# A change to a kernel

A Trainium2 kernel in raw Bass. Each change is traced through the code before it is run; then its result is given, and at the end why.

## The inputs

The reference program's inputs, by name, type and shape:

~~~text
x: float32 [3125, 128]
src: int32 [53125]
dst: int32 [53125]
edge_attr_32: float32 [53125, 32]
L0_gnn_W: float32 [128, 128]
L0_gnn_att: float32 [256]
L0_gnn_bias: float32 [128]
L1_gnn_Wq: float32 [128, 128]
L1_gnn_bq: float32 [128]
L1_gnn_Wk: float32 [128, 128]
L1_gnn_bk: float32 [128]
L1_gnn_Wv: float32 [128, 128]
L1_gnn_bv: float32 [128]
L1_gnn_We: float32 [32, 8]
L1_gnn_be: float32 [8]
L1_gnn_Wo: float32 [128, 128]
L1_gnn_bo: float32 [128]
L1_gnn_gamma: float32 [128]
L1_gnn_beta: float32 [128]
~~~

## The kernel

This version passes the check below. Parts that the changes do not touch are left out, as marked.

~~~python
from contextlib import ExitStack
import concourse.bass as bass
from concourse import mybir
F32 = mybir.dt.float32
BF16 = mybir.dt.bfloat16
I32 = mybir.dt.int32
ALU = mybir.AluOpType
ACT = mybir.ActivationFunctionType
AX = mybir.AxisListType
NODES, EDGES, F, ED, H = 3125, 53125, 128, 32, 8
DH = F // H
P = 128
BN = 125
BLOCKS = NODES // BN
TILES = -(-EDGES // P)
FULL = EDGES // P
REST = EDGES - FULL * P
GV = P // H
GROUPS = -(-(TILES + BLOCKS - 1) // GV)
VISITS = GROUPS * GV
USED = TILES + BLOCKS - 1
LASTQ = -(-(USED - (GROUPS - 1) * GV) // (P // 32))
QUARTERS = 4 * (GROUPS - 1) + LASTQ
SUMMED = QUARTERS * 4
UNROLL = 3
QV = 4
VP = 112
VK = VISITS // VP
GK = VP // GV
SLOT = DH + 2
W0 = F + H
W1 = 2 * F
ROW = 2 * P + 2
ATTR_C = 16
AG = -(-TILES // ATTR_C)
PAD_DST = 4000
BIG = float(2 ** 100)
LOW = -BIG
SLOPE = 0.2
CHUNKS = [(s, min(3, BLOCKS - s)) for s in range(0, BLOCKS, 3)]
PAIRS = -(-BLOCKS // 2)
FOURS = -(-BLOCKS // 4)
NORM_CHUNKS = 3
KV_BEHIND = 3
FAR = 10000.0
NODE_PARTS = [(0, 112), (112, BN)]
BATCHES = [(0, 3), (3, 6), (6, 8), (8, 11), (11, 14), (14, 16)]
BATCH_OF = [b for b, (lo, hi) in enumerate(BATCHES) for _ in range(lo, hi)]
NB = len(BATCHES)
QUARTER_BATCHES = [BATCH_OF[QV * j + QV - 1] + 1 for j in range(4)]
NS = NB - 2
SUM_SIGNALS = NS * (GROUPS - 1) + QUARTER_BATCHES[LASTQ - 1]
X_PARTS = [(0, 1), (1, 3), (3, 6), (6, len(CHUNKS))]
class Signal:
    def __init__(self, s, base):
        self.s, self.base = s, base
def gnn_kernel(nc, x, src, dst, edge_attr, w0, att, bias0, wq, bq, wk, bk, wv, bv, we, be, wo, bo, gamma,
               beta, out):
    ctx = ExitStack()
    def sb(name, shape, dt=F32):
        return ctx.enter_context(nc.sbuf_tensor(name, shape, dt))
    def sem(name):
        return ctx.enter_context(nc.semaphore(name))
    def wait(eng, s, value):
        if not isinstance(value, int) or value > 0:
            if isinstance(s, Signal):
                eng.wait_ge(s.s, s.base + value)
            else:
                eng.wait_ge(s, value)
    with ctx:
        edge_rows = nc.dram_tensor("edge_rows", (TILES + 1, ROW), I32, kind="Internal").ap()
        bias_rows = nc.dram_tensor("bias_rows", (TILES + 1, P * H), F32, kind="Internal").ap()
        attr_tail = nc.dram_tensor("attr_tail", (AG * ATTR_C, ED), F32, kind="Internal").ap()
        lid_rows = nc.dram_tensor("lid_rows", (VISITS, P), BF16, kind="Internal").ap()
        table0 = nc.dram_tensor("table0", (NODES, W0), F32, kind="Internal").ap()
        table1 = nc.dram_tensor("table1", (NODES, W1), F32, kind="Internal").ap()
# ... lines 77 to 87 left out
        G = sb("G", [P, UNROLL, GV, W1])
# ... lines 89 to 98 left out
        S = sb("S", [P, UNROLL, GV, BN])
        ST_ = sb("ST", [P, GV, P])
        ST = ST_[0:BN, :, :]
        ST_b = ST_[0:BN, :, :].rearrange("p v e -> p (v e)").bitcast(BF16)[:, 0:GV * P].rearrange("p (v e) -> p v e", v=GV)
        PV = sb("PV", [P, GV, H, SLOT])
# ... lines 104 to 144 left out
        FR = sb("FR", [P, 2, P])
        RH = sb("RH", [P, 2, GV])
        D = sb("D", [H, UNROLL, 2, GV + 1])
        CCM = sb("CCM", [P, 2, GV])
        CC = sb("CC", [P, 2])
        FF = sb("FF", [P, P])
        MM = sb("MM", [P, P])
        DD = sb("DD", [P, 2, P])
        EP = sb("EP", [P, 2, P])
        PS = sb("PS", [P, P])
        DF = sb("DF", [H, 2])
        R8 = sb("R8", [H, H])
        OHF = sb("OHF", [H, BN])
        AL = sb("AL", [BN, H])
# ... lines 159 to 176 left out
        FL = sb("FL", [TILES // QV, 2, QV])
# ... lines 178 to 183 left out
        WA = sb("WA", [P, F + 2 * H])
# ... lines 185 to 196 left out
        bank = [ctx.enter_context(nc.psum_tensor(f"bank{i}", [P, 512], F32)) for i in range(8)]
# ... lines 198 to 200 left out
        sT = bank[6]
# ... lines 202 to 229 left out
        NODE_SEMS = ("halves", "xc", "std", "inverse", "scales", "hn", "hT_ps", "hT", "feat", "feat_out", "feat_done")
        LOOP_SEMS = dict(S_ready=QUARTERS, distances=QUARTERS, t_done=2 * GROUPS - 1, st_ready=QUARTERS, expanded=8, qk_done=0,
# ... lines 232 to 240 left out
            def __init__(self, n):
                self.sem = {k: sem(f"{k}_{n}") for k in NODE_SEMS} | loop_sem
                self.base = {k: (n == 1) * v for k, v in LOOP_SEMS.items()}
            def __getitem__(self, k):
                return Signal(self.sem[k], self.base.get(k, 0))
        L = [Layer(0), Layer(1)]
# ... lines 247 to 249 left out
        NODE_SEMS = NODE_SEMS[:6]
        F_ = Layer("f")
        block = ctx.enter_context(nc.Block())
        def quarters(g):
            return 0 if g < 0 or g >= GROUPS else LASTQ if g == GROUPS - 1 else 4
        def gathered(n, u, j, i):
            rounds = sum(j < quarters(g) for g in range(u, GROUPS, UNROLL))
            return 16 * QV * (i + 1 + n * rounds)
        def sums_done(r, p):
            if r == GROUPS - 1:
                return NS * r + p + 1
            return 0 if r < 0 else NS * r + max(p - 1, 1)
        def wait_expanded(eng, n, g, j):
            if g < 2:
                wait(eng, L[n]["expanded"], 4 * g + j + 1)
            else:
                wait(eng, L[n]["mm_done"], sums_done(g - 2, (2, 3 if n else 2, 4, 4)[j]))
        def transposed(n, g, j):
            return 2 * g + 1 + j // 2 + (n if g or j > 2 else 0)
        def sums_bank(p):
            return ms[p % 2]
        def node_bank(k):
            return (ex + ms)[k % 4]
        def run_groups(step, behind=2):
            for g in range(GROUPS + behind):
                step(g, g % UNROLL, g // UNROLL, quarters(g), 0 < g <= GROUPS, quarters(g - 2))
        def has_attr(g, new):
            return new > 0 and not (isinstance(g, int) and g >= AG)
        def attr_done(q):
            return min(q + 1, AG) if isinstance(q, int) else q + 1
        @block.sync
        def _(sp):
            x_v = x.rearrange("(b p) f -> p b f", p=BN)
            def load_x(k):
                b0, b1 = CHUNKS[X_PARTS[k][0]][0], sum(CHUNKS[X_PARTS[k][1] - 1])
                for lo, hi in NODE_PARTS:
                    sp.dma_start(xs[lo:hi, b0:b1, :], x_v[lo:hi, b0:b1, :]).then_inc(s_x[k], 16)
# ... lines 287 to 295 left out
            def table_rows(n):
                b0, nb = CHUNKS[n]
                wait(sp, L[0]["feat_out"], n + 1)
                for lo, hi in NODE_PARTS:
                    sp.dma_start(table0_v[lo:hi, b0:b0 + nb, :], h0[lo:hi, b0:b0 + nb, :]).then_inc(s_tab[0], 16)
# ... lines 301 to 313 left out
            def load_ids(g, u):
                wait(sp, L[0]["t_done"], transposed(0, g - UNROLL, 3))
                sp.dma_start(lid_ring[32 * u:32 * u + 1, :],
                             lid_rows.rearrange("v e -> (v e)")[bass.ds(g * (GV * P), GV * P)].rearrange("(a c) -> a c", a=1)
                             ).then_inc(s_lid[u], 16)
# ... lines 319 to 321 left out
            sp.wait_ge(s_penfree, -(-GROUPS // 3))
            def step(g, u, i, new, mid, old):
                if not (isinstance(g, int) and g < UNROLL):
                    load_ids(g, u)
                if g % UNROLL or not has_attr(g, new):
                    return
                ng = min(UNROLL, AG - g)
                wait(sp, a_T, g)
                to = attr_in[:, 0:ng, :].rearrange("p u f -> p (u f)")
                for lo, hi in ((0, 112), (112, 127)):
                    sp.dma_start(to[lo:hi, :],
                                 bass.AP(tensor=edge_attr.tensor, offset=lo * TILES * ED + g * (ATTR_C * ED),
                                         ap=[[TILES * ED, hi - lo], [1, ng * ATTR_C * ED]])).then_inc(s_attr, 16)
                sp.dma_start(to[127:128, :], bass.AP(tensor=attr_tail.tensor, offset=g * (ATTR_C * ED),
                                                     ap=[[ng * ATTR_C * ED, 1], [1, ng * ATTR_C * ED]])).then_inc(s_attr, 16)
# ... lines 337 to 358 left out
        def _(pool):
            n = [0]
            Rep4 = Rep.rearrange("p r (v h) -> p r v h", h=H)
            def then(ins):
                n[0] += 1
                ins.then_inc(s_pool, 1)
                pool.wait_ge(s_pool, n[0])
# ... lines 366 to 401 left out
            for k, b in enumerate((bias0, bq, bk, bv, bo, gamma, beta)):
                pool.dma_start(rowv[:, k, :], b.rearrange("(a f) -> a f", a=1).to_broadcast([BN, F])).then_inc(s_r, 16)
            pool.dma_start(be_r[:, :], be.rearrange("(a f) -> a f", a=1).to_broadcast([P, H])).then_inc(s_r, 16)
            pool.wait_ge(s_v, 1)
            for c in range(QV):
# ... lines 407 to 409 left out
            def space(width):
                wait(pool, s_space, spaces[0])
                pool.memset(pad_flat[0:1, 0:width], 0).then_inc(s_space, 1)
                spaces[0] += 1
            def gathers(n, table, w):
                s = L[n]
                for g in range(GROUPS):
                    u = g % UNROLL
                    for j in range(quarters(g)):
                        if n == 1 and g == UNROLL - 1 and j == 0:
                            pool.wait_ge(s_ebt, VK * H)
                        wait(pool, s["pv_ready"], 4 * (g - UNROLL) + j + 1)
                        for v in range(QV * j, QV * j + QV):
                            space(300)
# ... lines 424 to 431 left out
            pool.wait_ge(s_bz, 16)
            wait(pool, L[0]["pv_ready"], 4 * (GROUPS - 1))
            for k in range(VK):
                pool.indirect_dma_start(bias_v[:, k, :, :].rearrange("p e h -> p (e h)"), None, bias_rows,
# ... lines 436 to 441 left out
        def _(act):
# ... lines 443 to 463 left out
            def spread(s, c):
                wait(act, s["xc"], c + 1)
                b0, nb = CHUNKS[c]
                act.activation(st[:, 4, b0:b0 + nb], mv[:, b0:b0 + nb, 1], ACT.Sqrt, bias=eps[:, 0:1]).then_inc(s.sem["std"], 1)
            def normalised(s, c, to, source, func):
                wait(act, s["scales"], c + 1)
                b0, nb = CHUNKS[c]
                for b in range(b0, b0 + nb):
                    last = act.activation(to[:, b, :], source[:, b, :], func, bias=st[:, 1, b:b + 1], scale=st[:, 5, b:b + 1])
                last.then_inc(s.sem["hn"], 1)
            def features0(n):
                b0, nb = CHUNKS[n]
                wait(act, L[0]["feat"], n + 1)
                got = ex[n % 2][0:BN, 0:nb * (F + 2 * H)].rearrange("p (b f) -> p b f", b=nb)
                act.activation(h0[:, b0:b0 + nb, :], got[:, :, 0:W0], ACT.Copy).then_inc(L[0].sem["feat_out"], 1)
                act.activation(nd[:, b0:b0 + nb, 0:H], got[:, :, W0:W0 + H], ACT.Copy).then_inc(L[0].sem["feat_done"], 1)
# ... lines 480 to 507 left out
            def layer(n):
                s = L[n]
                pen_f = pen[:, :, :].rearrange("p g e -> p (g e)")
                def one_hot(g, u, j):
                    wait(act, s["mm_done"], sums_done(g - UNROLL, QUARTER_BATCHES[j] - 1))
                    for v in range(QV * j, QV * j + QV):
                        last = act.activation(S[:, u, v, :], iota_n[:, 0:BN], ACT.Abs,
                                              bias=lid[:, bass.ds(g * GV + v, 1)], scale=-1.0)
                    last.then_inc(s.sem["distances"], 1)
                    wait(act, s["distances"], 4 * g + j + 1)
                    act.activation(S[:, u, QV * j:QV * j + QV, :], S[:, u, QV * j:QV * j + QV, :], ACT.Relu,
                                   bias=ones[:, 0:1], scale=-1.0).then_inc(s.sem["S_ready"], 1)
                def evac(g, j):
                    if j == 2 and g:
                        wait(act, s["hop2"], g)
                    else:
                        wait(act, s["t_done"], transposed(1, g, j))
                    wait_expanded(act, 1, g - 1, j)
                    act.activation(ST[:, QV * j:QV * j + QV, :], tp[j % 2][0:BN, :].rearrange("p (v e) -> p v e", v=QV),
                                   ACT.Copy).then_inc(s.sem["st_ready"], 1)
                def step(g, u, i, new, mid, old):
                    q = g - 1
                    k = 2 - n
                    following = (g + 1) % UNROLL
                    if mid and n == 0:
                        wait(act, s["scoreT"], q + 1)
                        wait(act, s["dd_ready"], q)
                        act.activation(esT[:, :], sT[:, P:2 * P], ACT.Copy).then_inc(s.sem["esT_ready"], 1)
                    if n == 0:
                        for j in range(new):
                            one_hot(g, u, j)
                    elif new:
                        if g == 0:
                            one_hot(g, u, 0)
                            one_hot(g, u, 1)
                            evac(g, 0)
                            evac(g, 1)
                        for j in range(2, new):
                            one_hot(g, u, j)
                        for j in range(2, new):
                            evac(g, j)
                    if mid:
                        wait(act, s["dd_ready"], q + 1)
                        wait(act, s["al_mm"], q)
                        act.activation(EP[:, 0:k, :], DD[:, 0:k, :], ACT.Exp).then_inc(s.sem["p_ready"], 1)
                    if n and quarters(g + 1):
                        one_hot(g + 1, following, 0)
                    if n == 0 and mid and q < AG:
                        wait(act, a_mm, q + 1)
                        act.activation(eb_nat[:, bass.ds(q * (ATTR_C * H), ATTR_C * H)], sm[:, 256:256 + ATTR_C * H],
                                       ACT.Copy).then_inc(a_out, 1)
                    if new:
                        if n == 0 and has_attr(g, new):
                            wait(act, a_T, g + 1)
                            wait(act, a_mm, g)
                            act.activation(attrT[:, :], tp[0][:, :], ACT.Copy).then_inc(a_Te, 1)
                    if mid:
                        wait(act, s["al_mm"], q + 1)
                        wait(act, s["rescaled"], q)
                        act.activation(AL[:, :], sm[0:BN, 128:128 + H], ACT.Exp).then_inc(s.sem["al_ready"], 1)
                    if new:
                        wait(act, s["m_done"], g - UNROLL + 1)
                        if n == 0:
                            wait(act, s["ps_ready"], g - UNROLL + 1)
                        act.activation(pcur[:, u, :], pen_f[:, bass.ds(g * (P + 1), P + 1)], ACT.Copy).then_inc(s.sem["pcur_ready"], 1)
                    if n and quarters(g + 1):
                        one_hot(g + 1, following, 1)
                    if mid:
                        wait(act, s["al_mm"], q + 1)
                        wait(act, s["mm_done"], sums_done(q - 1, NB - 1))
                        act.activation(PV[:, :, :, DH:DH + k].rearrange("p v h k -> p (v h) k"),
                                       sT[:, 2 * P:(2 + k) * P].rearrange("p (k c) -> p c k", k=k), ACT.Copy).then_inc(s.sem["pcols"], 1)
                    for j in range(min(quarters(g + 1), 2) if n else 0):
                        evac(g + 1, j)
# ... lines 582 to 585 left out
            def keys_values(p):
                nb = min(2, BLOCKS - 2 * p)
                wait(act, L[1]["feat"], 2 * p + nb)
                act.activation(kv[:, 2 * p:2 * p + nb, :], node_bank(p)[0:BN, 0:nb * 2 * F].rearrange("p (b f) -> p b f", b=nb),
                               ACT.Copy).then_inc(s_kvb, 1)
# ... lines 591 to 609 left out
            def msgs_transposed(n):
                act.wait_ge(s_fT, n + 1)
                wait(act, s_fo, n - 1)
                nb = CHUNKS[n][1]
                act.activation(HT[:, n % 2, 0:nb * BN], tp[n % 2][:, 0:nb * BN], ACT.Copy).then_inc(s_fTe, 1)
# ... lines 615 to 622 left out
        def _(pe):
# ... lines 624 to 631 left out
            def transposes(s, n, b0, nb):
                wait(pe, s["hn"], n + 1)
                wait(pe, s["hT"], n - 1)
                for k in range(nb):
                    last = pe.transpose(tp[n % 2][:, k * BN:k * BN + BN], hn[:, b0 + k, :], ident[0:BN, 0:BN])
                last.then_inc(s.sem["hT_ps"], 1)
            wait(pe, s_wc, 2)
            def features(n):
                wait(pe, L[0]["hT"], n + 1)
                wait(pe, L[0]["feat_out"], n - 1)
                wait(pe, L[0]["feat_done"], n - 1)
                for k in range(CHUNKS[n][1]):
                    last = pe.matmul(ex[n % 2][0:BN, k * (F + 2 * H):(k + 1) * (F + 2 * H)], HT[:, n % 2, k * BN:k * BN + BN],
                                     WA[:, :], start=True, stop=True)
                last.then_inc(L[0].sem["feat"], 1)
# ... lines 647 to 681 left out
            def layer(n):
# ... lines 683 to 685 left out
                def spread_ids(g, u, i, j):
                    if j == 0:
                        pe.wait_ge(s_lid[u], 16 * (i + 1))
                    wait(pe, s["st_ready"], 4 * g + j - 1)
                    if j == 0:
                        wait(pe, a_Te, attr_done(g - 1))
                    last = pe.matmul(tp[j % 2][0:BN, :], ones_b[32 * u:32 * u + 1, :],
                                     lid_ring[32 * u:32 * u + 1, j * QV * P:(j + 1) * QV * P], start=True, stop=True)
                    if j % 2:
                        last.then_inc(s.sem["t_done"], 1)
                def one_hot_T(g, u, j):
                    wait(pe, s["S_ready"], 4 * g + j + 1)
                    wait(pe, s["st_ready"], 4 * g + j - 1)
                    for k in range(QV):
                        last = pe.transpose(tp[j % 2][0:BN, k * P:k * P + P], S[:, u, QV * j + k, :], ident[:, :])
                    if j % 2 or (j == 2 and g == 0):
                        last.then_inc(s.sem["t_done"], 1)
# ... lines 703 to 718 left out
                def sums(g, u, p):
                    r, ur = g - 2, (u + 1) % UNROLL
                    lo, hi = BATCHES[p]
                    if p == 0:
                        wait(pe, s["pcols"], r + 1)
                    wait(pe, s["pv_ready"], 4 * r + (hi - 1) // QV + 1)
                    wait(pe, s["acc_added"], GV * (r if p >= 2 else r - 1) + BATCHES[p - 2][1])
                    for v in range(lo, hi):
                        at = (v - lo) * H * SLOT
# ... lines 728 to 730 left out
                    if p > 1 or r == GROUPS - 1:
                        last.then_inc(s.sem["mm_done"], 1)
                def step(g, u, i, new, mid, old):
                    q = g - 1
                    if new and n == 0:
                        spread_ids(g, u, i, 0)
                        spread_ids(g, u, i, 1)
                    if mid:
                        wait(pe, s["scores_ready"], q + 1)
                        wait(pe, s["pcols"], q)
                        wait(pe, s["dd_ready"], q)
                        if n == 0:
                            wait(pe, s["es_ready"], q + 1)
                            wait(pe, s["esT_ready"], q)
                            pe.transpose(sT[:, P:2 * P], es[:, 1, :, :].rearrange("p v h -> p (v h)"), ident[:, :])
                        pe.transpose(sT[:, 0:P], sc[:, :, :].rearrange("p v h -> p (v h)"), ident[:, :]).then_inc(s.sem["scoreT"], 1)
                    if new:
                        pe.load(regs, offs[1 if n else 2][:, bass.ds(g * GV, GV)])
# ... lines 749 to 808 left out
                    if mid:
# ... lines 810 to 815 left out
                        if n == 0:
                            wait(pe, a_out, attr_done(q))
                        pe.matmul(sm[0:BN, 128:128 + H], OHF[:, :], R8[:, :], start=True, stop=True).then_inc(s.sem["al_mm"], 1)
                    if 3 * old > 10:
                        sums(g, u, 5)
# ... lines 821 to 827 left out
            def keys_values(n):
                b0, nb = CHUNKS[n]
                wait(pe, L[1]["hT"], n + 1)
                for b in range(b0, b0 + nb):
                    if b % 2 == 0:
                        wait(pe, s_kvb, b // 2 - 3)
                    to = node_bank(b // 2)[0:BN, (b % 2) * 2 * F:(b % 2 + 1) * 2 * F]
                    pe.matmul(to, HT_all[:, b * BN:b * BN + BN], Wqkv[:, F:3 * F], start=True, stop=False)
                    pe.matmul(to, ones_b[0:96, :], bias3[:, :], start=False, stop=True).then_inc(L[1].sem["feat"], 1)
# ... lines 837 to 858 left out
            def projected(n):
                b0, nb = CHUNKS[n]
                pe.wait_ge(s_fTe, n + 1)
                wait(pe, s_fh, n - 1)
                for k in range(nb):
                    last = pe.matmul(ex[n % 2][0:BN, k * F:k * F + F], HT[:, n % 2, k * BN:k * BN + BN], Wo[:, :],
                                     start=True, stop=True)
                last.then_inc(s_fo, 1)
# ... lines 867 to 876 left out
        def _(ve):
            n_v = [0]
            def then(ins):
                n_v[0] += 1
                ins.then_inc(s_v, 1)
                ve.wait_ge(s_v, n_v[0])
# ... lines 883 to 913 left out
            def visits_by_cut(to, limit, cut, op):
                then(ve.tensor_tensor(cmpb[:, VK * to:VK * to + VK, :], cut.unsqueeze(1).to_broadcast([VP, VK, nb_]),
                                      limit.unsqueeze(2).to_broadcast([VP, VK, nb_]), op))
            visits_by_cut(0, vstat[:, 0, :], visit, ALU.is_le)
            then(ve.tensor_reduce(vstat[:, 1, :], cmpb[:, 0:VK, :], AX.X, ALU.add))
# ... lines 919 to 922 left out
            for k in range(2):
                ve.tensor_scalar(attblk[:, k * H:k * H + H], headmask[:, :], attc[:, k:k + 1], None, op0=ALU.mult).then_inc(s_v, 1)
            n_v[0] += 2
            ve.wait_ge(s_v, n_v[0])
            ve.sem_inc(s_watt, 1)
            def halves_of(s, c, source):
                b0, nb = CHUNKS[c]
                for b in range(b0, b0 + nb):
                    last = ve.bn_stats(halves[:, b, :], source[:, b, :])
                last.then_inc(s.sem["halves"], 1)
            def moments(s, c):
                wait(ve, s["halves"], c + 1)
                b0, nb = CHUNKS[c]
                for b in range(b0, b0 + nb):
                    last = ve.bn_aggr(mv[:, b, :], halves[:, b, :])
                last.then_inc(s.sem["xc"], 1)
            def inverses(s, c):
                wait(ve, s["std"], c + 1)
                b0, nb = CHUNKS[c]
                ve.reciprocal(st[:, 5, b0:b0 + nb], st[:, 4, b0:b0 + nb]).then_inc(s.sem["inverse"], 1)
            def shifts(s, c):
                wait(ve, s["inverse"], c + 1)
                b0, nb = CHUNKS[c]
                ve.scalar_tensor_tensor(st[:, 1, b0:b0 + nb], mv[:, b0:b0 + nb, 0], -1.0, st[:, 5, b0:b0 + nb],
                                        op0=ALU.mult, op1=ALU.mult).then_inc(s.sem["scales"], 1)
            def transposed0(n):
                wait(ve, L[0]["hT_ps"], n + 1)
                wait(ve, L[0]["feat"], n - 1)
                nb = CHUNKS[n][1]
                ve.tensor_copy(HT[:, n % 2, 0:nb * BN], tp[n % 2][:, 0:nb * BN]).then_inc(L[0].sem["hT"], 1)
            def visit_blocks():
                then(ve.tensor_scalar(vstat[:, 3, :], vstat[:, 2, :], float(TILES), None, op0=ALU.min))
                then(ve.tensor_scalar(vstat[:, 4, :], vstat[:, 3, :], FAR, None, op0=ALU.subtract))
                visits_by_cut(1, vstat[:, 3, :], first_in, ALU.is_le)
                visits_by_cut(2, vstat[:, 4, :], tile, ALU.is_lt)
                ve.tensor_reduce(vstat[:, 5, :], cmpb[:, VK:2 * VK, :], AX.X, ALU.add).then_inc(s_v, 1)
                n_v[0] += 1
                then(ve.tensor_reduce(vstat[:, 6, :], cmpb[:, 2 * VK:3 * VK, :], AX.X, ALU.add))
                then(ve.tensor_tensor(vstat[:, 1, :], vstat[:, 1, :], vstat[:, 5, :], ALU.add))
                then(ve.tensor_tensor(vstat[:, 1, :], vstat[:, 1, :], vstat[:, 6, :], ALU.subtract))
                then(ve.tensor_scalar(vstat[:, 5, :], vstat[:, 1, :], float(BLOCKS - 1), None, op0=ALU.min))
                then(ve.tensor_scalar(vstat[:, 6, :], vstat[:, 5, :], float(BN), None, op0=ALU.mult))
            def visit_rows():
                ve.wait_ge(s_rows, 16 * VK)
# ... lines 967 to 971 left out
                then(ve.tensor_tensor(lid_v[:, :, :], rows_f[:, :, P + 1:2 * P + 1],
                                      vstat[:, 6, :].unsqueeze(2).to_broadcast([VP, VK, P]), ALU.subtract))
                then(ve.tensor_copy(chain_b[:, :, :, :].rearrange("p m k h -> p (m k) h"),
                                    vstat[:, 7:9, :].rearrange("p m k -> p (m k)").unsqueeze(2).to_broadcast([VP, 2 * VK, H])))
                ve.sem_inc(s_vlid, 1)
                ve.tensor_copy(lid_b, lid_v[:, :, :]).then_inc(s_lidb, 1)
# ... lines 978 to 995 left out
            wait(ve, L[0]["feat_done"], len(CHUNKS))
            then(ve.tensor_tensor(nst[:, 0, :, :], h0[:, :, F:W0], nd[:, :, 0:H], ALU.add))
            ve.scalar_tensor_tensor(nd[:, :, H:2 * H], nst[:, 0, :, :], SLOPE, nst[:, 0, :, :], op0=ALU.mult,
                                    op1=ALU.max).then_inc(s_v, 1)
            n_v[0] += 1
            ve.wait_ge(s_v, n_v[0])
            then(ve.tensor_copy(nd3[:, :, 0, :], nd[:, :, :]))
            then(ve.tensor_tensor(nd[:, :, :], nd[:, :, :], nd3[:, :, 0, :], ALU.subtract))
            then(ve.tensor_copy(nd3[:, :, 1, :], nd[:, :, :]))
            then(ve.tensor_tensor(nd[:, :, :], nd[:, :, :], nd3[:, :, 1, :], ALU.subtract))
            ve.tensor_copy(nd3[:, :, 2, :], nd[:, :, :]).then_inc(L[0].sem["feat_done"], 1)
            ve.wait_ge(s_w, 16 * 4)
            ve.wait_ge(s_r, 16 * 12)
            ve.tensor_reduce(Hsel[:, :], ident[:, :].rearrange("p (v h) -> p h v", h=H), AX.X, ALU.add).then_inc(s_v, 1)
            ve.tensor_scalar(Wqkv[:, 0:F], Wqkv[:, 0:F], DH ** -0.5, None, op0=ALU.mult).then_inc(s_v, 1)
            n_v[0] += 2
            then(ve.tensor_scalar(rowv[:, 1, :], rowv[:, 1, :], DH ** -0.5, None, op0=ALU.mult))
            for c in range(-(-GROUPS // 3)):
                ng = min(3, GROUPS - 3 * c)
                ve.wait_ge(s_pene, c + 1)
                d = prod[:, c % 2, 0:ng * (P + 2)].rearrange("p (g e) -> p g e", g=ng)
                ve.tensor_tensor(pen[:, 3 * c:3 * c + ng, :], d[:, :, 0:P + 1], d[:, :, 1:P + 2], ALU.subtract).then_inc(s_penfree, 1)
            ve.wait_ge(s_penfree, -(-GROUPS // 3))
            ve.wait_ge(s_vte, 8)
            ve.wait_ge(s_bz, 16)
            def bias_parts():
                kv_rows = rowv[0:96, 2:4, :].rearrange("p k f -> p (k f)")
                wait(ve, a_mm, AG)
                then(ve.memset(bias3, 0.0))
                then(ve.tensor_copy(bias_hi, kv_rows))
                ve.tensor_copy(bias3[0:1, :], bias_hi[0:1, :]).then_inc(s_v, 1)
                n_v[0] += 1
                then(ve.tensor_tensor(bias_rest, kv_rows, bias_hi, ALU.subtract))
                then(ve.tensor_copy(bias_hi, bias_rest))
                ve.tensor_copy(bias3[32:33, :], bias_hi[32:33, :]).then_inc(s_v, 1)
                n_v[0] += 1
                then(ve.tensor_tensor(bias_rest, bias_rest, bias_hi, ALU.subtract))
                ve.tensor_copy(bias3[64:65, :], bias_rest[64:65, :]).then_inc(s_bias3, 1)
            def layer(n):
                s = L[n]
                k = 2 - n
                acc_f = acc[:, :, :].rearrange("p b f -> p (b f)")
                def step(g, u, i, new, mid, old):
                    q, r = g - 1, g - 2
                    uq, ur = (u + 2) % UNROLL, (u + 1) % UNROLL
                    score = sT[:, 0:P] if n else smax[:, :]
                    p0 = pcur[:, uq, 0:P]
                    p1 = pcur[:, uq, 1:P + 1]
                    d, e = D[:, uq, :, :], D[:, u, :, :]
                    off = []
                    def load_offsets(k):
                        if old:
                            half = regs[k * GV // 2:(k + 1) * GV // 2]
                            ve.load(half, offs[0][:, bass.ds(r * GV + k * (GV // 2), GV // 2)])
                            off.extend(ve.snap(x, min_val=0, max_val=(BLOCKS - 1) * H * SLOT) for x in half)
                    def node_rows(j):
                        if j >= new or n == 1:
                            return
                        wait(ve, s["t_done"], transposed(0, g, j))
                        wait_expanded(ve, 0, g - 1, j)
                        ve.tensor_scalar(ST_b[:, QV * j:QV * j + QV, :],
                                         tp[j % 2][0:BN, :].rearrange("p (v e) -> p v e", v=QV), node, None,
                                         op0=ALU.is_equal).then_inc(s.sem["st_ready"], 1)
                    def qk_product(j):
                        if j >= new or n == 0:
                            return
                        ve.wait_ge(s_gath[u][j], gathered(n, u, j, i))
                        wait_expanded(ve, 1, g, j)
                        wait(ve, s["score_parts"], 4 * g + j - 1)
                        ve.tensor_tensor(prod[:, j % 2, :].rearrange("p (v f) -> p v f", v=QV),
                                         ex[j % 2][:, :].rearrange("p (v f) -> p v f", v=QV),
                                         G[:, u, QV * j:QV * j + QV, 0:F], ALU.mult).then_inc(s.sem["qk_done"], 1)
                    def qk_sum(j):
                        if j >= new or n == 0:
                            return
                        wait(ve, s["qk_done"], 4 * g + j + 1)
                        wait(ve, s["scores_ready"], g)
                        ve.tensor_reduce(raw[:, QV * j:QV * j + QV, :].rearrange("p v h -> p (v h)"),
                                         prod[:, j % 2, :].rearrange("p (c d) -> p c d", d=DH), AX.X,
                                         ALU.add).then_inc(s.sem["score_parts"], 1)
                    def part_sum(half):
                        if n == 1 or 2 * half >= new:
                            return
                        wait_expanded(ve, 0, g, 2 * half + 1)
                        wait(ve, s["scoreT"], g)
                        wait(ve, s["score_parts"], g)
                        last = ve.tensor_reduce(es[:, :, 8 * half:8 * half + 8, :].rearrange("p k v h -> p v k h"),
                                                ex[half][:, 0:8 * 6 * H].rearrange("p (v t k h) -> p v k h t", v=8, t=3, k=2),
                                                AX.X, ALU.add)
                        if 2 * half + 2 >= new:
                            last.then_inc(s.sem["es_ready"], 1)
                    def add_rows():
                        if not mid or (isinstance(g, int) and q >= BLOCKS):
                            return
                        for to, row in ((xs, 0),) if n == 0 else ((hn, 4), (xs, 6)):
                            block = to[:, :, :].rearrange("p b f -> p (b f)")[:, bass.ds(q * F, F)]
                            last = ve.tensor_tensor(block, block, rowv[:, row, :], ALU.add)
                        if q == BLOCKS - 1:
                            last.then_inc(s.sem["rows_added"], 1)
                    def score_sum():
                        if not new or n == 1:
                            return
                        for j in range(new):
                            ve.wait_ge(s_gath[u][j], gathered(n, u, j, i))
                        wait(ve, s["es_ready"], g + 1)
                        wait(ve, s["scores_ready"], g)
                        ve.tensor_tensor(raw[:, :, :], es[:, 0, :, :],
                                         G[:, u, :, F:W0], ALU.add).then_inc(s.sem["score_parts"], 1)
                    def scores():
                        if not new:
                            return
                        wait(ve, s["score_parts"], 4 * g + new if n else g + 1)
                        wait(ve, s["scoreT"], g)
                        if n == 0:
                            ve.scalar_tensor_tensor(sc[:, :, :], raw[:, :, :], SLOPE, raw[:, :, :], op0=ALU.mult,
                                                    op1=ALU.max).then_inc(s.sem["scores_ready"], 1)
                        else:
                            ve.tensor_tensor(sc[:, :, :].rearrange("p v h -> p (v h)"), raw[:, :, :].rearrange("p v h -> p (v h)"),
                                             ebias[:, :, :].rearrange("p v h -> p (v h)")[:, bass.ds(g * P, P)],
                                             ALU.add).then_inc(s.sem["scores_ready"], 1)
                    def loop_max():
                        if not mid or n == 1:
                            return
                        wait(ve, s["scoreT"], q + 1)
                        wait(ve, s["esT_ready"], q + 1)
                        wait(ve, s["f_done"], q)
                        ve.tensor_tensor(smax[:, :], sT[:, 0:P], esT[:, :], ALU.max).then_inc(s.sem["smax_ready"], 1)
                    def edge_scans():
                        if not mid:
                            return
                        wait(ve, s["pcur_ready"], q + 1)
                        if n == 0:
                            wait(ve, s["smax_ready"], q + 1)
                        else:
                            wait(ve, s["scoreT"], q + 1)
                        wait(ve, s["rh_ready"], q)
                        ve.tensor_tensor_scan(FR[:, 0, :], p0, score, LOW, ALU.add, ALU.max)
                        ve.tensor_tensor_scan(FR[:, 1, :], p1[:, ::-1], score[:, ::-1], LOW, ALU.add, ALU.max).then_inc(s.sem["edge_scans"], 1)
                    def edge_maxima():
                        if not mid:
                            return
                        wait(ve, s["edge_scans"], q + 1)
                        wait(ve, s["hop1"], q)
                        ve.tensor_tensor(RH[:, :, :], Vsel[:, :].unsqueeze(1).to_broadcast([P, 2, GV]),
                                         FR[:, :, P - 1:P].to_broadcast([P, 2, GV]), ALU.mult).then_inc(s.sem["rh_ready"], 1)
                    def visit_scans():
                        if not mid:
                            return
                        wait(ve, s["hop1"], q + 1)
                        wait(ve, s["carry"], q)
                        wait(ve, s["hop2"], q)
                        ve.tensor_tensor_scan(d[:, 0, 1:GV + 1], chain_pen[:, 0, bass.ds(q * GV, GV)], sm[0:H, 0:GV],
                                              d[:, 0, 0:1], ALU.add, ALU.max)
                        ve.tensor_tensor_scan(d[:, 1, GV - 1::-1], chain_pen[:, 1, bass.ds(q * GV, GV)],
                                              sm[0:H, GV:2 * GV][:, ::-1], LOW, ALU.add, ALU.max).then_inc(s.sem["x_done"], 1)
                    def carry():
                        if not mid:
                            return
                        wait(ve, s["x_done"], q + 1)
                        ve.tensor_copy(e[:, 0, 0:1], d[:, 0, GV:GV + 1]).then_inc(s.sem["carry"], 1)
                    def outer_maxima():
                        if not mid:
                            return
                        wait(ve, s["hop2"], q + 1)
                        wait(ve, s["cc_done"], q)
                        ve.tensor_tensor(CCM[:, :, :], sm[:, 64:64 + 2 * GV].rearrange("p (k v) -> p k v", k=2),
                                         Vsel[:, :].unsqueeze(1).to_broadcast([P, 2, GV]), ALU.mult).then_inc(s.sem["cc_mul"], 1)
                    def outer_columns():
                        if not mid:
                            return
                        wait(ve, s["cc_mul"], q + 1)
                        wait(ve, s["df"], 2 * q)
                        wait(ve, s["m_done"], q)
                        ve.tensor_reduce(CC[:, :], CCM[:, :, :], AX.X, ALU.add).then_inc(s.sem["cc_done"], 1)
                    def forward_maxima():
                        if not mid:
                            return
                        wait(ve, s["cc_done"], q + 1)
                        wait(ve, s["m_done"], q)
                        ve.tensor_tensor_scan(FF[:, :], p0, score, CC[:, 0:1], ALU.add, ALU.max).then_inc(s.sem["f_done"], 1)
                    def node_maxima():
                        if not mid:
                            return
                        wait(ve, s["f_done"], q + 1)
                        wait(ve, s["dd_ready"], q)
                        wait(ve, s["df"], 2 * q)
                        ve.tensor_tensor_scan(MM[:, ::-1], p1[:, ::-1], FF[:, ::-1], CC[:, 1:2], ALU.add, ALU.max).then_inc(s.sem["m_done"], 1)
                    def differences():
                        if not mid:
                            return
                        wait(ve, s["m_done"], q + 1)
                        wait(ve, s["p_ready"], q)
                        if n == 0:
                            ve.tensor_tensor(DD[:, 1, :], esT[:, :], MM[:, :], ALU.subtract)
                        ve.tensor_tensor(DD[:, 0, :], sT[:, 0:P], MM[:, :], ALU.subtract).then_inc(s.sem["dd_ready"], 1)
                        wait(ve, s["al_mm"], q)
                        wait(ve, s["r8_ready"], q)
                        ve.tensor_tensor(DF[:, 0:1], CC[0:H, 0:1], MM[0:H, 0:1], ALU.subtract).then_inc(s.sem["df"], 1)
                        ve.tensor_scalar(OHF[:, :], iota_n[0:H, 0:BN], first_lid[:, bass.ds(q, 1)], None, op0=ALU.is_equal)
                    def shrink():
                        if not mid:
                            return
                        wait(ve, s["df"], 2 * q + 1)
                        ve.tensor_scalar(DF[:, 1:2], DF[:, 0:1], 0.0, -200.0, op0=ALU.min, op1=ALU.max).then_inc(s.sem["df"], 1)
                    def shrink_heads():
                        if not mid:
                            return
                        wait(ve, s["df"], 2 * q + 2)
                        wait(ve, s["al_mm"], q)
                        ve.tensor_scalar(R8[:, :], ident[0:H, 0:H], DF[:, 1:2], None, op0=ALU.mult).then_inc(s.sem["r8_ready"], 1)
                    def loop_weights():
                        if not mid or n == 1:
                            return
                        wait(ve, s["p_ready"], q + 1)
                        wait(ve, s["al_mm"], q)
                        ve.scalar_tensor_tensor(PS[:, :], p0, 0.0, EP[:, 1, :], op0=ALU.is_lt, op1=ALU.mult).then_inc(s.sem["ps_ready"], 1)
                    def weigh(j):
                        if j >= old:
                            return
                        wait(ve, s["pcols"], r + 1)
                        wait(ve, s["mm_done"], sums_done(r - 1, NB - 1))
                        c0 = F if n else 0
                        rows = G[:, ur, QV * j:QV * j + QV, c0:c0 + F].rearrange("p v (h d) -> p v h d", h=H)
                        ve.tensor_tensor(PV[:, QV * j:QV * j + QV, :, 0:DH], rows,
                                         PV[:, QV * j:QV * j + QV, :, DH:DH + 1].to_broadcast([P, QV, H, DH]), ALU.mult).then_inc(s.sem["pv_ready"], 1)
                    def rescale():
                        if not old:
                            return
                        wait(ve, s["al_ready"], r + 1)
                        wait(ve, s["acc_added"], GV * r)
                        a = acc_f[:, bass.ds(off[0], H * SLOT)].rearrange("p (h k) -> p h k", h=H)
                        ve.tensor_tensor(a, a, AL[:, :].unsqueeze(2).to_broadcast([BN, H, SLOT]), ALU.mult).then_inc(s.sem["rescaled"], 1)
                    def add(v):
                        if v >= old * QV:
                            return
                        if v == 0:
                            wait(ve, s["rescaled"], r + 1)
                        lo, hi = BATCHES[BATCH_OF[v]]
                        if v == lo and BATCH_OF[v] == 0 and mid:
                            wait(ve, s["hop1"], q + 1)
                        elif v == lo and BATCH_OF[v] == 1 and mid:
                            wait(ve, s["hop2"], q + 1)
                        elif v == lo:
                            wait(ve, s["mm_done"], sums_done(r, BATCH_OF[v]))
                        wait(ve, s["acc_added"], GV * r + v)
                        a = acc_f[:, bass.ds(off[v], H * SLOT)]
                        o = sums_bank(BATCH_OF[v])[0:BN, (v - lo) * H * SLOT:(v - lo + 1) * H * SLOT]
                        ve.tensor_tensor(a, a, o, ALU.add).then_inc(s.sem["acc_added"], 1)
                    if n == 0 and g == GROUPS - 1:
                        bias_parts()
                    node_rows(0)
                    load_offsets(0)
                    weigh(0)
                    node_rows(1)
                    load_offsets(1)
                    loop_max()
                    weigh(1)
                    edge_scans()
                    rescale()
                    edge_maxima()
                    node_rows(2)
                    visit_scans()
                    add(0)
                    add(1)
                    carry()
                    node_rows(3)
                    add(2)
                    weigh(2)
                    outer_maxima()
                    add(3)
                    outer_columns()
                    add(4)
                    forward_maxima()
                    add(5)
                    node_maxima()
                    add(6)
                    differences()
                    weigh(3)
                    add(7)
                    shrink()
                    qk_product(0)
                    add(8)
                    shrink_heads()
                    qk_sum(0)
                    add(9)
                    part_sum(0)
                    qk_product(1)
                    add(10)
                    loop_weights()
                    qk_sum(1)
                    add(11)
                    qk_product(2)
                    add(12)
                    qk_sum(2)
                    add(13)
                    qk_product(3)
                    part_sum(1)
                    score_sum()
                    qk_sum(3)
# ... lines 1295 to 1301 left out
            accs = acc[:, :, :].rearrange("p b (h k) -> p b h k", h=H)
            lsum, pself = accs[:, :, :, DH], accs[:, :, :, DH + 1]
            def flat(t):
                return t.rearrange("p b (h d) -> p b h d", d=DH)
            accm = accs[:, :, :, 0:DH]
            def part_of(k):
                last = CHUNKS[min(k + NORM_CHUNKS, len(CHUNKS)) - 1]
                return slice(CHUNKS[k][0], last[0] + last[1])
            def loop_norms(b):
                then(ve.tensor_tensor(nst[:, 0, b, :], lsum[:, b, :], pself[:, b, :], ALU.add))
                ve.scalar_tensor_tensor(nst[:, 2, b, :], nst[:, 0, b, :], 0.0, pself[:, b, :], op0=ALU.is_equal,
                                        op1=ALU.add).then_inc(s_v, 1)
                n_v[0] += 1
                then(ve.scalar_tensor_tensor(nst[:, 3, b, :], nst[:, 0, b, :], 0.0, nst[:, 0, b, :], op0=ALU.is_equal,
                                             op1=ALU.add))
                then(ve.reciprocal(nst[:, 4, b, :], nst[:, 3, b, :]))
            wait(ve, L[0]["rows_added"], 1)
            def residuals(c):
                b0, nb = CHUNKS[c]
                b = slice(b0, b0 + nb)
                wide = [BN, nb, H, DH]
                then(ve.tensor_tensor(flat(hn[:, b, :]), flat(h0[:, b, 0:F]), nst[:, 2, b, :].unsqueeze(3).to_broadcast(wide), ALU.mult))
                then(ve.tensor_tensor(flat(hn[:, b, :]), flat(hn[:, b, :]), accm[:, b, :, :], ALU.add))
                then(ve.tensor_tensor(flat(hn[:, b, :]), flat(hn[:, b, :]), nst[:, 4, b, :].unsqueeze(3).to_broadcast(wide), ALU.mult))
                then(ve.tensor_tensor(xs[:, b, :], hn[:, b, :], xs[:, b, :], ALU.add))
            for k in range(len(CHUNKS) + 1):
# ... lines 1328 to 1339 left out
            for i in range(FOURS):
                nb = min(4, BLOCKS - 4 * i)
                ve.wait_ge(s_qmm, i + 1)
                ve.tensor_tensor(q_sb[:, 4 * i:4 * i + nb, :], node_bank(i)[0:BN, 0:nb * F].rearrange("p (b f) -> p b f", b=nb),
                                 rowv[:, 1, :].unsqueeze(1).to_broadcast([BN, nb, F]), ALU.add).then_inc(s_q, 1)
            ve.wait_ge(s_q, FOURS)
            then(ve.memset(D[:, :, :, :], LOW))
# ... lines 1347 to 1351 left out
            def messages(c):
                b0, nb = CHUNKS[c]
                b = slice(b0, b0 + nb)
                if c % NORM_CHUNKS == 0:
                    p = part_of(c)
                    then(ve.tensor_scalar(nst[:, 0, p, :], lsum[:, p, :], 1e-8, None, op0=ALU.add))
                    then(ve.reciprocal(nst[:, 1, p, :], nst[:, 0, p, :]))
                ve.tensor_tensor(flat(work2[:, b, :]), accm[:, b, :, :], nst[:, 1, b, :].unsqueeze(3).to_broadcast([BN, nb, H, DH]),
                                 ALU.mult).then_inc(s_fin_on, 1)
            def outcome(c):
                b0, nb = CHUNKS[c]
                b = slice(b0, b0 + nb)
                wait(ve, F_["hn"], c + 1)
                ve.tensor_tensor(work[:, b, :], work[:, b, :], rowv[:, 5, :].unsqueeze(1).to_broadcast([BN, nb, F]),
                                 ALU.mult).then_inc(s_gain, 1)
                ve.wait_ge(s_gain, c + 1)
                ve.tensor_tensor(work[:, b, :], work[:, b, :], xs[:, b, :], ALU.add).then_inc(s_res, 1)
# ... lines 1369 to 1386 left out
_INS = ['x', 'src', 'dst', 'edge_attr_32', 'L0_gnn_W', 'L0_gnn_att', 'L0_gnn_bias', 'L1_gnn_Wq', 'L1_gnn_bq',
        'L1_gnn_Wk', 'L1_gnn_bk', 'L1_gnn_Wv', 'L1_gnn_bv', 'L1_gnn_We', 'L1_gnn_be', 'L1_gnn_Wo', 'L1_gnn_bo',
        'L1_gnn_gamma', 'L1_gnn_beta']
_OUTS = [((3125, 128), 'float32')]
def kernel(**inputs):
# ... lines 1392 to 1397 left out
    for name in _INS:
        a = _np.ascontiguousarray(inputs[name])
        arrays[f"in_{name}_dram"] = a
        args.append(nc.dram_tensor(f"in_{name}_dram", a.shape, _mybir.dt.from_np(a.dtype), kind="ExternalInput").ap())
    for i, (shape, dtype) in enumerate(_OUTS):
        dt = _mybir.dt.from_np(_np.dtype(dtype))
        args.append(nc.dram_tensor(f"out_{i}_dram", shape, dt, kind="ExternalOutput").ap())
# ... lines 1405 to 1409 left out
~~~

## The check

Each version is built for the chip and then run in the instruction-level simulator with its race detector on. The run must end, and the outputs must be finite and agree with the reference within bounds. A version can fail by a data race, a semaphore race, a deadlock, NaN or inf, wrong values, a read of memory that it has not written, or a refusal by the build. The simulator fills memory that was never written with NaN and refuses most reads of bytes that still belong to an earlier tile. The race detector takes semaphore waits and drains, with what follows from them, as order. Queue order serves between TensorE's matmuls and transposes, except in the row-tile case below; on another engine it does not order a compute instruction's write after an earlier compute instruction's read, whatever the distance. It also counts as data races, when nothing orders them, two engines on one PSUM bank and 32-partition quadrant, reads included; two matmuls from different row tiles of one tiling mode into one bank and quadrant; and two Pool instructions in which different Q7 cores both read or both write the same 16 partitions, the cores being counted from each operand's start partition. A wait on an engine's compute instruction covers its earlier compute instructions. Most reads of SBUF or PSUM bytes last written under another tensor's name are refused, padding included.

## Change 1, to the kernel above

~~~diff
--- before.py
+++ after.py
@@ -1035,6 +1035,7 @@
                 s = L[n]
                 k = 2 - n
                 acc_f = acc[:, :, :].rearrange("p b f -> p (b f)")
+                p_edges = sT[:, 2 * P:3 * P].rearrange("p (v h) -> p v h", h=H)
                 def step(g, u, i, new, mid, old):
                     q, r = g - 1, g - 2
                     uq, ur = (u + 2) % UNROLL, (u + 1) % UNROLL
@@ -1212,12 +1213,14 @@
                     def weigh(j):
                         if j >= old:
                             return
-                        wait(ve, s["pcols"], r + 1)
+                        wait(ve, s["al_mm"], r + 1)
+                        if mid:
+                            wait(ve, s["scoreT"], q + 1)
                         wait(ve, s["mm_done"], sums_done(r - 1, NB - 1))
                         c0 = F if n else 0
                         rows = G[:, ur, QV * j:QV * j + QV, c0:c0 + F].rearrange("p v (h d) -> p v h d", h=H)
                         ve.tensor_tensor(PV[:, QV * j:QV * j + QV, :, 0:DH], rows,
-                                         PV[:, QV * j:QV * j + QV, :, DH:DH + 1].to_broadcast([P, QV, H, DH]), ALU.mult).then_inc(s.sem["pv_ready"], 1)
+                                         p_edges[:, QV * j:QV * j + QV, :].unsqueeze(3).to_broadcast([P, QV, H, DH]), ALU.mult).then_inc(s.sem["pv_ready"], 1)
                     def rescale():
                         if not old:
                             return
~~~

### Trace

1. The diff, hunk by hunk.
- Hunk 1 adds `p_edges`, a view of `sT[:, 256:384]` as [128, 16, 8]. `sT = bank[6]`, PSUM.
- Hunk 2, waits: `weigh` drops the wait on `pcols` ≥ r+1, gains `al_mm` ≥ r+1 and, when `mid`, `scoreT` ≥ q+1.
- Hunk 2, operand: the multiplier comes from `p_edges` (bank 6) in place of `PV[..., DH:DH+1]` (SBUF).

2. Legality and shape. The instruction has `rows` in SBUF, one tensor input in PSUM, and its output in SBUF. The Trainium skill, "PSUM — Partial Sum Buffer", allows VectorE at most one PSUM tensor input; this has one. The slice is [128, 4, 8], broadcast to [128, 4, 8, 16], like the output. ScalarE's copy maps column 256 + (v h) to slot DH, so the element mapping is the same.

3. Who writes columns 256:384? The TensorE writer is in the left-out lines of `step` (749 to 815). ScalarE reads those columns after `wait(act, s["al_mm"], q + 1)`, in step g = q+1. `weigh` in step g waits for `al_mm` ≥ r+1 = g−1, which TensorE raises in step g−1. That is the count ScalarE used for the same group, so the first read, at g = 2 with `al_mm` ≥ 1, follows the write as far as ScalarE's does.

4. Does TensorE's score transpose collide on bank 6? In step g it writes `sT[:, P:2 * P]` and `sT[:, 0:P]`, then raises `scoreT` to g. `weigh` waits for `scoreT` ≥ q+1 = g, so it comes after. The transpose of step g+1 waits for `dd_ready` ≥ g and `scores_ready` ≥ g+1. `scores` is not in the printed call list; its call would lie in lines 1295 to 1301, after `weigh(3)`. A wait on it covers earlier VectorE instructions. In step 27 `new` is 0, but step 28 has no transpose. This closes on the `scores_ready` wait, provided the call sits there.

5. Is the removed `pcols` wait still implied? GROUPS: TILES = 416, (416+24)/16 rounds up to 28; steps run 0 to 29, `mid` holds for 1 to 28. ScalarE's copy in step g−1 reads bank 6 and raises `pcols` to g−1. TensorE's transposes in step g wait `pcols` ≥ q = g−1, then raise `scoreT` to g, for which `weigh` waits. So for g = 2 to 28 the order follows through TensorE.

6. Last trip, g = 29, r = 27, `old` = LASTQ = 2, `mid` false. No `scoreT` wait. `weigh(0)` waits for `al_mm` ≥ 28 and `mm_done` ≥ sums_done(26, 5) = 108. ScalarE's copy in step 28 has the same two waits: `al_mm` ≥ 28 and sums_done(q−1 = 26, 5) = 108. Both then read bank 6 on all four quadrants. Earlier VectorE waits in step 28 reach ScalarE only through `p_ready` and `al_ready` ≥ 27, both raised before that copy. No printed wait orders the pair, and the check counts reads by two engines on one bank and quadrant as a race.

7. Correction to the count in step 4: group 27 has `new` = LASTQ = 2, so `scores_ready` reaches 28 in step 27 and covers step 28's transpose. `new` is 0 only in steps 28 and 29.

8. An earlier neighbour: ScalarE's `esT` copy. Layer 0, step 2: `wait(act, s["scoreT"], q + 1)` = 2, `dd_ready` ≥ 1, then it reads `sT[:, P:2 * P]`. VectorE's order in step 2 is `node_rows(0)`, `load_offsets(0)`, `weigh(0)`, `node_rows(1)`, `load_offsets(1)`, `loop_max()`. `weigh(0)` now reads bank 6 once `scoreT` ≥ 2, the same increment that releases ScalarE. The wait `esT_ready` ≥ q+1 stands in `loop_max`, after `weigh(0)`. The `mm_done` wait is sums_done(−1, 5) = 0 and is skipped. `node_rows(0)` waits only on TensorE signals: `t_done` ≥ 5 and `expanded` ≥ 5. Before the change `weigh(0)` touched no PSUM, so no order was needed. Now two engines read bank 6, partitions 0 to 127, released by one event; the skill page of step 2 states that disjoint columns and read against read still collide. This repeats for g = 2 to 28.

9. Overwrite of the columns. TensorE refills 256:384 for group q within step g, before raising `al_mm` to g; `p_ready` for that group follows `differences()`. `weigh(3)` comes after `differences()`, and reads group r's values. Its old guard was the SBUF copy. Whether the writer waits on `pv_ready` lies in left-out lines, so this stays open as a further race or wrong values.

10. Deadlock? Step g's transposes wait on `scores_ready`, `pcols`, `dd_ready`, `es_ready`, `esT_ready`, all from step g−1, and on `spread_ids` before them, whose `st_ready` ≥ 4g comes from step g−1. `loop_max` already waits on `scoreT`; moving it ahead of `node_rows(1)` needs nothing from that call. No cycle appears.

11. Weighing. The first fault is step 8: `weigh(0)` against the `esT` copy on bank 6 in layer 0, step 2, unordered on every schedule by the printed waits. Step 6 is a second such pair at the end, and step 9 is possible. The forecast is a data race, a PSUM bank conflict.

Verdict before the run: it fails with a data race (chance of passing: 2 in 100).

### Result

The version failed with a data race.

~~~text
PsumBankConflict: PSUM bank conflict (core 0): Activation READ(bank6) and the earlier DVE READ(bank6) both use PSUM bank 6, partitions 0-31, and nothing orders them: the earlier instruction is DVE instruction #173 and engine Activation is only synchronized with DVE instructions through #170.
Prior Instruction I-19293 : DVE TensorTensor wait:S[scoreT]>=2 out=[dt.float32@PV_set:[[2304, 128], [18, 32], [1, 16]]] in=[dt.float32@G_set:[[12288, 128], [256, 4], [1, 128]], dt.float32@bank6_set+256:[[512, 128], [1, 32], [0, 16]]] op=AluOpType.mult  update:S[pv_ready]++1
Current Instruction I-5165 : ACT Activation wait:S[dd_ready]>=1 out=[dt.float32@esT_set:[[128, 128], [1, 128]]] in=[dt.float32@bank6_set+128:[[512, 128], [1, 128]], 0, 1, 0] func=ActivationFunctionType.Copy  update:S[esT_ready]++1
~~~

## Trying a fix

Step 8 found it: DVE #173, `weigh(0)` after `scoreT`>=2, and the `esT` copy share bank 6, with Activation synchronized only through #170. A repair needs `esT_ready` before layer 0's reads, `pcols` for step 6's last trip, and `weigh(3)` before `differences()` for step 9's likely overwrite.

~~~diff
--- before.py
+++ after.py
@@ -1217,4 +1217,8 @@
                         if mid:
                             wait(ve, s["scoreT"], q + 1)
+                            if n == 0:
+                                wait(ve, s["esT_ready"], q + 1)
+                        else:
+                            wait(ve, s["pcols"], r + 1)
                         wait(ve, s["mm_done"], sums_done(r - 1, NB - 1))
                         c0 = F if n else 0
@@ -1273,6 +1277,6 @@
                     node_maxima()
                     add(6)
+                    weigh(3)
                     differences()
-                    weigh(3)
                     add(7)
                     shrink()
~~~

Each `weigh` now follows the `esT` copy in layer 0 and, on trip 29, the `pcols` copy. With `weigh(3)` ahead of `differences()`, `dd_ready` covers all four reads before `p_ready` releases the likely refill of columns 256:384. The `esT_ready` wait could deadlock, but `loop_max` already needs that count and nothing printed between feeds it. The left-out TensorE lines are the remaining risk; a pass is likely. Chance of passing: 85 in 100.

The patched version passed the check.

The run confirms that the patched version passes (not run on a chip). The `esT_ready` wait orders layer 0's reads behind the `esT` copy and cures the reported fault. It gives up the overlap of `weigh(0)` with that copy and puts `node_rows(1)` behind that wait too. No run tested the `pcols` branch or the moved `weigh(3)` alone. The move guesses at the left-out TensorE lines and is not shown to be needed.

## Why change 1 failed

The check counts two engines on one PSUM bank and quadrant as a race unless waits or drains order them, reads included. The Trainium skill, "PSUM — Partial Sum Buffer", agrees: it measured this pairing, disjoint columns too, raising a collision error with mostly wrong read data, so the change could fail on a chip too, where the two overlap in time. Before the change, `weigh` read SBUF, and `loop_max` waited for `esT_ready` before touching the bank.

The trace in hindsight. Step 8 decided it and named the reported pair.

Step 4 is false in "In step 27 `new` is 0, but step 28 has no transpose": `quarters(27)` = LASTQ = 2, and step 28 has `mid` true, so it transposes. Step 7 corrected both halves.

Step 6 is false in "only through `p_ready` and `al_ready` ≥ 27": in step 28 VectorE also waits for `pcur_ready` ≥ 28 and, in layer 0, for `esT_ready` and `p_ready` ≥ 28. ScalarE raises these before its column copy too, so the step's conclusion stands. The failing run did not reach that pair; in the patched version the `pcols` wait orders it.

Steps 3, 4 and 9 rested on left-out lines. Step 9's doubt stays open: the failing run stopped before it could show an overwrite, and the patched version reads ahead of `differences()`, so its pass does not tell whether the old place of `weigh(3)` was unsafe.

To carry over. When an operand moves from an SBUF copy to its PSUM source, list every other engine's access to that bank in the same 32-partition quadrants, reads and other columns included, and find the waits or drains that order each pair, directly or through a third engine. One increment that releases both engines does not by itself order either against the other.
